# A change to a kernel

A Trainium2 kernel in Tile for eight cores. Each change is traced through the code before it is run; then its result is given, and at the end why.

## The inputs

From the reference program:

~~~python
kernel_name = 'mk_xattn_ffn_d1_seqx_r4_a1f975'
~~~

The reference program's inputs, by name, type and shape, before any split over the cores:

~~~text
x: bfloat16 [4, 512, 512]
ctx_1024: bfloat16 [4, 512, 256]
L0_xattn_Wq: bfloat16 [512, 512]
L0_xattn_bq: bfloat16 [512]
L0_xattn_Wk: bfloat16 [256, 512]
L0_xattn_bk: bfloat16 [512]
L0_xattn_Wv: bfloat16 [256, 512]
L0_xattn_bv: bfloat16 [512]
L0_xattn_Wkv_dca: bfloat16 [256, 1024]
L0_xattn_bkv_dca: bfloat16 [1024]
L0_xattn_qn_w: bfloat16 [32]
L0_xattn_qn_b: bfloat16 [32]
L0_xattn_kn_w: bfloat16 [32]
L0_xattn_kn_b: bfloat16 [32]
L0_xattn_kn_dca_w: bfloat16 [32]
L0_xattn_kn_dca_b: bfloat16 [32]
L0_xattn_Wo: bfloat16 [512, 512]
L0_xattn_bo: bfloat16 [512]
L0_ffn_gate_w: bfloat16 [64, 512]
L0_ffn_w_gate: bfloat16 [64, 352, 512]
L0_ffn_w_up: bfloat16 [64, 352, 512]
L0_ffn_w_down: bfloat16 [64, 512, 352]
L0_ffn_sh_gate: bfloat16 [704, 512]
L0_ffn_sh_up: bfloat16 [704, 512]
L0_ffn_sh_down: bfloat16 [512, 704]
~~~

## The kernel

This version passes the check below. Parts that the changes do not touch are left out, as marked.

~~~python
from contextlib import ExitStack
import concourse.bass as bass
from concourse import mybir
from concourse.masks import make_identity
BF = mybir.dt.bfloat16
F32 = mybir.dt.float32
I32 = mybir.dt.int32
ALU = mybir.AluOpType
ACTF = mybir.ActivationFunctionType
AX = mybir.AxisListType
RG = [list(range(8))]
CORES = ("core_a", "core_b", "hbm")
D, H, HD, NK, NDCA = 512, 16, 32, 496, 16
NE, F, CAP, FS = 8, 352, 384, 704
NT = 16
FT = [(0, 128), (128, 128), (256, 96)]
ST = [(i * 128, min(128, FS - i * 128)) for i in range(6)]
DUMMY = 2048
def input_shard_spec():
    return {
        "x": (("core_a", "core_b"), "hbm", None),
        "ctx_1024": (("core_a", "core_b"), None, None),
        "L0_ffn_w_gate": (CORES, None, None),
        "L0_ffn_w_up": (CORES, None, None),
        "L0_ffn_w_down": (CORES, None, None),
    }
def kernel(tc, ins, outs):
    nc = tc.nc
    out = outs[0]
    V, S, G, PE = nc.vector, nc.scalar, nc.gpsimd, nc.tensor
    A = {k.replace("L0_xattn_", "").replace("L0_ffn_", ""): v for k, v in ins.items()}
    ydram = nc.dram_tensor("ydram", [2048 + CAP, D], BF, kind="Internal")
    xall = nc.dram_tensor("xall", [2048, D], BF, kind="Internal")
    with ExitStack() as es:
        cst = es.enter_context(tc.sbuf_pool(name="cst", bufs=1))
        wts = es.enter_context(tc.sbuf_pool(name="wts", bufs=1))
        ptr = es.enter_context(tc.psum_pool(name="ptr", bufs=2))
        S.preload_act_table_set("natural_log_exp_and_others")
        pid = V.partition_id()
        p1 = es.enter_context(ExitStack())
        stg = p1.enter_context(tc.sbuf_pool(name="stg", bufs=4))
        at = p1.enter_context(tc.sbuf_pool(name="at", bufs=1))
        tmp = p1.enter_context(tc.sbuf_pool(name="tmp", bufs=2))
        pb = p1.enter_context(tc.psum_pool(name="pb", bufs=2))
        cb = at.tile([128, 4, 256], BF, name="cb")
        nc.sync.dma_start(out=cb[:], in_=A["ctx_1024"][0, :, :].rearrange("(a p) d -> p a d", p=128))
        xb = at.tile([128, 2, D], BF, name="xb")
        nc.sync.dma_start(out=xb[:], in_=A["x"][0, :, :].rearrange("(a p) d -> p a d", p=128))
        wkv = at.tile([128, 2, 2, D], BF, name="wkv")
        nc.scalar.dma_start(out=wkv[:, :, 0, :], in_=A["Wk"][:, :].rearrange("(a p) d -> p a d", p=128))
        nc.scalar.dma_start(out=wkv[:, :, 1, :], in_=A["Wv"][:, :].rearrange("(a p) d -> p a d", p=128))
        wq = at.tile([128, 4, D], BF, name="wq")
        nc.sync.dma_start(out=wq[:], in_=A["Wq"][:, :].rearrange("(a p) d -> p a d", p=128))
        aff0 = at.tile([6, 32], BF, name="aff0")
        for i, nm in enumerate(("qn_w", "qn_b", "kn_w", "kn_b", "kn_dca_w", "kn_dca_b")):
            nc.scalar.dma_start(out=aff0[i:i + 1, :], in_=A[nm][:].unsqueeze(0))
        wdc = at.tile([128, 2, 1024], BF, name="wdc")
        nc.scalar.dma_start(out=wdc[:], in_=A["Wkv_dca"][:, :].rearrange("(a p) d -> p a d", p=128))
        ident = cst.tile([128, 128], BF, name="ident")
        make_identity(nc, ident[:])
        brow = at.tile([1, 3072], BF, name="brow")
        for nm, o, n in (("bk", 512, 512), ("bv", 1024, 512), ("bq", 0, 512), ("bkv_dca", 1536, 1024), ("bo", 2560, 512)):
            nc.gpsimd.dma_start(out=brow[:, o:o + n], in_=A[nm][:].unsqueeze(0))
        ones = cst.tile([128, 128], BF, name="ones")
        V.memset(ones[:], 1.0)
        onesr = at.tile([1, 512], BF, name="onesr")
        V.memset(onesr[:], 1.0)
        epsc = cst.tile([128, 2], F32, name="epsc")
        V.memset(epsc[:, 0:1], 1e-5)
        V.memset(epsc[:, 1:2], 1e-6)
        hmn = at.tile([128, 128], BF, name="hmn")
        V.memset(hmn[:], 0.0)
        for r in range(4):
            V.memset(hmn[32 * r:32 * r + 32, 32 * r:32 * r + 32], 1.0 / HD)
        selj = cst.tile([16, 8, 16], BF, name="selj")
        G.memset(selj[:], 1.0)
        G.affine_select(out=selj[:], in_=selj[:], compare_op=ALU.is_equal, fill=0.0, base=0, pattern=[[0, 8], [1, 16]], channel_multiplier=-1)
        bmask = cst.tile([128, 8, 32], BF, name="bmask")
        G.memset(bmask[:], 1.0)
        G.affine_select(out=bmask[:], in_=bmask[:], compare_op=ALU.is_ge, fill=0.0, base=0, pattern=[[-16, 8], [0, 32]], channel_multiplier=1)
        G.affine_select(out=bmask[:], in_=bmask[:], compare_op=ALU.is_ge, fill=0.0, base=15, pattern=[[16, 8], [0, 32]], channel_multiplier=-1)
        dve_only = [False]
        def evac(o, i, k):
            if dve_only[0] or k % 3 < 2:
                V.tensor_copy(o, i)
            else:
                S.copy(o, i)
        cnt = [0]
        def next_evac(o, i):
            evac(o, i, cnt[0])
            cnt[0] += 1
        wgT = wts.tile([128, 4, NE * F], BF, name="wgT")
        wuT = wts.tile([128, 4, NE * F], BF, name="wuT")
        wdT = wts.tile([128, NE, 3, D], BF, name="wdT")
        shT = wts.tile([128, 2, 4, FS], BF, name="shT")
        sdT = wts.tile([128, 6, D], BF, name="sdT")
        def weight_units():
            for i, nm in enumerate(("sh_gate", "sh_up")):
                t = stg.tile([128, 6, D], BF, name="sg")
                nc.sync.dma_start(out=t[:, 0:5, :], in_=A[nm][0:640, :].rearrange("(a p) d -> p a d", p=128))
                nc.sync.dma_start(out=t[:64, 5, :], in_=A[nm][640:704, :])
                for f2 in range(3):
                    n = 256 if f2 < 2 else 192
                    ps = ptr.tile([128, 4, 256], BF, name="tr")
# ... lines 105 to 111 left out
            t = stg.tile([128, 4, FS], BF, name="sg")
            nc.sync.dma_start(out=t[:], in_=A["sh_down"][:, :].rearrange("(a p) f -> p a f", p=128))
            for f2 in range(3):
                ps = ptr.tile([128, 2, 512], BF, name="tr")
# ... lines 116 to 127 left out
            for c in range(4):
                t0, t1 = (0, 6, 12, 18, 22)[c], (0, 6, 12, 18, 22)[c + 1]
                for nm, dst in (("w_gate", wgT), ("w_up", wuT)):
                    t = stg.tile([128, 6, D], BF, name="sg")
                    src = A[nm][:, :, :].flatten_outer_dims()
                    nc.sync.dma_start(out=t[:, 0:t1 - t0, :], in_=src[t0 * 128:t1 * 128, :].rearrange("(a p) d -> p a d", p=128))
                    for tp in range(t0, t1, 2):
                        ps = ptr.tile([128, 4, 256], BF, name="tr")
# ... lines 136 to 140 left out
                t = stg.tile([128, 2, 4, F], BF, name="sg")
                src = A["w_down"][:, :, :].flatten_outer_dims()
                nc.sync.dma_start(out=t[:].rearrange("p e a f -> p (e a) f"), in_=src[c * 1024:(c + 1) * 1024, :].rearrange("(a p) f -> p a f", p=128))
                for e2 in range(2):
                    e = c * 2 + e2
                    ps = ptr.tile([128, 2, 512], BF, name="tr")
# ... lines 147 to 151 left out
                ps = ptr.tile([128, 2, 512], BF, name="tr")
# ... lines 153 to 157 left out
        units = weight_units()
        def pump(n=1):
            for _ in range(n):
                if next(units, "end") == "end":
                    return
        def row_norm(dst, src, eps, f32dst=None):
            st = tmp.tile([128, 2, 6], F32, name="st")
            mv = tmp.tile([128, 2, 2], F32, name="mv")
            for a in range(2):
                V.bn_stats(st[:, a, :], src[:, a, :])
                V.bn_aggr(mv[:, a, :], st[:, a, :])
            rs = tmp.tile([128, 2], F32, name="rs")
            ve = tmp.tile([128, 2], F32, name="ve")
            S.activation(ve[:], mv[:, :, 1], ACTF.Ln, bias=epsc[:, 0:1])
            S.activation(rs[:], ve[:], ACTF.Exp, scale=-0.5)
            for a in range(2):
                V.tensor_scalar(dst[:, a, :], src[:, a, :], mv[:, a, 0:1], rs[:, a:a + 1], ALU.subtract, ALU.mult)
        def transpose_rows(dst, src, k0=0):
            ps = ptr.tile([128, 4, 256], BF, name="tr")
            for a in range(2):
                for k in range(4):
                    PE.transpose(ps[:, k, a * 128:(a + 1) * 128], src[:, a, k * 128:(k + 1) * 128], ident[:])
            evac(dst[:], ps[:], k0)
        def centre(dst, src, groups, eng):
            sm = tmp.tile([src.shape[0], groups], F32, name="csm")
            mn = tmp.tile([src.shape[0], groups], F32, name="cmn")
            V.reduce_sum(sm[:], src, AX.X)
            V.tensor_scalar_mul(mn[:], sm[:], 1.0 / HD)
            m = mn[:]
            if len(src.shape) == 4:
                m = m.rearrange("p (a h) -> p a h", a=src.shape[1]).unsqueeze(3)
            else:
                m = m.unsqueeze(2)
            eng.tensor_tensor(dst, src, m.to_broadcast(list(src.shape)), ALU.subtract)
        cT = at.tile([128, 2, 512], BF, name="cT")
        psc = ptr.tile([128, 2, 512], BF, name="tr")
        for a in range(4):
            for k in range(2):
                PE.transpose(psc[:, k, a * 128:(a + 1) * 128], cb[:, a, k * 128:(k + 1) * 128], ident[:])
        V.tensor_copy(cT[:], psc[:])
        wkv5 = wkv[:].rearrange("p a f (h t d) -> p a (f h) t d", t=2, d=HD)
        wk3 = wkv[:].rearrange("p a f (h t d) -> p (a f h) t d", t=2, d=HD)[:, :, 0, :]
        wkc = at.tile([128, 2, H, HD], BF, name="wkc")
        centre(wkc[:].rearrange("p a h d -> p (a h) d"), wk3, 32, V)
        bkv5 = brow[:, 512:1536].rearrange("o (h t d) -> o h t d", t=2, d=HD)
        bkc = at.tile([1, H, HD], BF, name="bkc")
        centre(bkc[:], bkv5[:, :, 0, :], 16, V)
        xa = at.tile([128, 2, D], BF, name="xa")
        row_norm(xa, xb, 1e-5)
        xaT = at.tile([128, 4, 256], BF, name="xaT")
        transpose_rows(xaT, xa)
        wqc = wq
        centre(wqc[:].rearrange("p a (h d) -> p (a h) d", d=HD), wq[:].rearrange("p a (h d) -> p (a h) d", d=HD), 64, G)
        bqc = brow[:, 0:512].rearrange("o (h d) -> o h d", d=HD)
        centre(bqc, bqc, 16, V)
        aff4 = at.tile([6, 4, 32], BF, name="aff4")
        V.tensor_copy(aff4[:], aff0[:].unsqueeze(1).to_broadcast([6, 4, 32]))
        psa = ptr.tile([128, 6], BF, name="tr")
        PE.transpose(psa[:], aff4[:].rearrange("p a b -> p (a b)"), ident[:6, :6])
        aff = at.tile([128, 6], F32, name="aff")
        V.tensor_copy(aff[:], psa[:])
        sc = float(HD) ** -0.5
        V.tensor_scalar_mul(aff[:, 0:2], aff[:, 0:2], sc)
        vsb = at.tile([128, 4, H, HD + 1], BF, name="vsb")
        G.memset(vsb[:, :, :, HD:HD + 1], 1.0)
        kT = at.tile([128, 4, 512], BF, name="kT")
        G.memset(kT[:, :, NK:512], 0.0)
        qT = at.tile([128, 4, 256], BF, name="qT")
        def head_norm(dst, ps, pv, n, ac):
            sq = tmp.tile([128, 512], BF, name="hsq")
            S.square(sq[:, :n], ps)
            PE.matmul(pv, hmn[:], sq[:, :n], start=True, stop=True)
            rs = tmp.tile([128, 512], F32, name="hrs")
            S.activation(rs[:, :n], pv, ACTF.Ln, bias=epsc[:, 1:2])
            S.activation(rs[:, :n], rs[:, :n], ACTF.Exp, scale=-0.5)
            kn = tmp.tile([128, 512], BF, name="hkn")
            V.scalar_tensor_tensor(kn[:, :n], ps, aff[:, ac:ac + 1], rs[:, :n], ALU.mult, ALU.mult)
            return kn
        for b in range(4):
            ps = pb.tile([128, 2, 512], F32, name="big")
            for k in range(2):
                PE.matmul(ps[:, 0, :], wkc[:, k, 4 * b:4 * b + 4, :], cT[:, k, :], start=(k == 0), stop=False)
            PE.matmul(ps[:, 0, :], bkc[:, 4 * b:4 * b + 4, :], onesr[:], start=False, stop=True)
            kn = head_norm(None, ps[:, 0, :], ps[:, 1, :], 512, 2)
            V.tensor_scalar(kT[:, b, 0:NK], kn[:, 0:NK], aff[:, 3:4], None, ALU.add)
            pump(1)
        for b2 in range(2):
            ps = pb.tile([128, 2, 512], F32, name="big")
            for j in range(2):
                b = b2 * 2 + j
                o = ps[:, 0, j * 256:(j + 1) * 256]
                for k in range(4):
                    PE.matmul(o, wqc[:, k, b * 128:(b + 1) * 128], xaT[:, k, :], start=(k == 0), stop=False)
                PE.matmul(o, bqc[:, 4 * b:4 * b + 4, :], onesr[:, :256], start=False, stop=True)
            qn = head_norm(None, ps[:, 0, :], ps[:, 1, :], 512, 0)
            V.tensor_scalar(qT[:, 2 * b2:2 * b2 + 2, :], qn[:].rearrange("p (b t) -> p b t", b=2), aff[:, 1:2], None, ALU.add)
            pump(1)
        for kt in range(4):
            np_ = 128 if kt < 3 else NK - 384
            ps = pb.tile([128, 512], F32, name="sm")
            for k in range(2):
                PE.matmul(ps[:np_, :], cT[:, k, kt * 128:kt * 128 + np_], wkv5[:, k, :, 1, :], start=(k == 0), stop=False)
            PE.matmul(ps[:np_, :], ones[0:1, :np_], bkv5[:, :, 1, :], start=False, stop=True)
            S.copy(vsb[:np_, kt, :, 0:HD], ps[:np_, :].rearrange("p (h d) -> p h d", d=HD))
            pump(1)
        sqk = at.tile([128, 4, 512], BF, name="sqk")
        sqq = at.tile([128, 4, 256], BF, name="sqq")
        G.tensor_tensor(sqk[:], kT[:], kT[:], ALU.mult)
        G.tensor_tensor(sqq[:], qT[:], qT[:], ALU.mult)
        pn = pb.tile([128, 96], F32, name="sm")
        hs4 = hmn[:].rearrange("p (r d) -> p r d", d=HD)[:, :, 0]
        for b in range(4):
            for a in range(2):
                PE.matmul(pn[:, (a * 4 + b) * 4:(a * 4 + b) * 4 + 4], sqq[:, b, a * 128:(a + 1) * 128], hs4, start=True, stop=True)
            for kt in range(4):
                PE.matmul(pn[:, 32 + (kt * 4 + b) * 4:36 + (kt * 4 + b) * 4], sqk[:, b, kt * 128:(kt + 1) * 128], hs4, start=True, stop=True)
        mx = tmp.tile([128, 2], BF, name="mx")
        V.reduce_max(mx[:, 0:1], pn[:, 0:32], AX.X)
        V.reduce_max(mx[:, 1:2], pn[:, 32:96], AX.X)
        pmx = ptr.tile([1, 2, 128], BF, name="tr")
        for i in range(2):
            PE.transpose(pmx[:, i, :], mx[:, i:i + 1], ident[:])
        m2 = tmp.tile([1, 2], F32, name="m2")
        V.reduce_max(m2[:], pmx[:], AX.X)
        flag = at.tile([1, 1], I32, name="flag")
        V.tensor_scalar(flag[:], m2[:, 0:1], m2[:, 1:2], 70.0 * 70.0 / 1024.0, ALU.mult, ALU.is_gt)
        wdk = wdc[:, :, 0:512].rearrange("p a (h d) -> p a h d", d=HD)
        centre(wdk, wdk, 32, G)
        wdcc = wdc
        bdc = brow[:, 1536:2048].rearrange("o (h d) -> o h d", d=HD)
        centre(bdc, bdc, 16, V)
        psd = pb.tile([128, 2, 512], F32, name="big")
        for b in range(4):
            for k in range(2):
                PE.matmul(psd[:, 0, b * 16:(b + 1) * 16], wdcc[:, k, b * 128:(b + 1) * 128], cT[:, k, NK:512], start=(k == 0), stop=False)
            PE.matmul(psd[:, 0, b * 16:(b + 1) * 16], bdc[:, 4 * b:4 * b + 4, :], onesr[:, :16], start=False, stop=True)
        kdn = head_norm(None, psd[:, 0, :64], psd[:, 1, :64], 64, 4)
        bdk = at.tile([128, 4, 4, 16], BF, name="bdk")
        G.memset(bdk[:], 0.0)
        for r in range(4):
            V.tensor_scalar(bdk[32 * r:32 * r + 32, :, r, :], kdn[32 * r:32 * r + 32, :64].rearrange("p (b j) -> p b j", j=16), aff[32 * r:32 * r + 32, 5:6], None, ALU.add)
        psv0 = pb.tile([16, 512], F32, name="sm")
        for k in range(2):
            PE.matmul(psv0[:], cT[:, k, NK:512], wdc[:, k, 512:1024], start=(k == 0), stop=False)
        PE.matmul(psv0[:], ones[0:1, :16], brow[:, 2048:2560], start=False, stop=True)
        vd = at.tile([16, 512], BF, name="vd")
        S.copy(vd[:], psv0[:])
        bdv = at.tile([128, 2, 8, HD], BF, name="bdv")
        psv = pb.tile([128, 2, 256], F32, name="sm")
        for hf in range(2):
            PE.matmul(psv[:, hf, :], selj[:].rearrange("j h k -> j (h k)"), vd[:, hf * 256:(hf + 1) * 256], start=True, stop=True)
        for hf in range(2):
            V.tensor_tensor(bdv[:, hf, :, :], psv[:, hf, :].rearrange("p (h d) -> p h d", d=HD), bmask[:], ALU.mult)
        pss = pb.tile([128, 2, 256], F32, name="sm")
        for a in range(2):
            for b in range(4):
                PE.matmul(pss[:, a, b * 64:(b + 1) * 64], qT[:, b, a * 128:(a + 1) * 128], bdk[:, b, :, :], start=True, stop=True)
        sd3 = pss[:].rearrange("p a (h j) -> p (a h) j", j=16)
        md = tmp.tile([128, 32], F32, name="md")
        V.reduce_max(md[:], sd3, AX.X)
        sd = tmp.tile([128, 32, 16], F32, name="hrs")
        V.tensor_tensor(sd[:], sd3, md[:].unsqueeze(2).to_broadcast([128, 32, 16]), ALU.subtract)
        ed = tmp.tile([128, 32, 16], F32, name="hrs")
        S.activation(ed[:], sd[:], ACTF.Exp)
        zd = tmp.tile([128, 32], F32, name="zd")
        V.reduce_sum(zd[:], ed[:], AX.X)
        rd = tmp.tile([128, 32], F32, name="rd")
        V.reciprocal(rd[:], zd[:])
        pd = tmp.tile([128, 32, 16], BF, name="hkn")
        V.tensor_tensor(pd[:], ed[:], rd[:].unsqueeze(2).to_broadcast([128, 32, 16]), ALU.mult)
        pst = ptr.tile([128, 4, 128], BF, name="tr")
        pdT = at.tile([128, 4, 128], BF, name="pdT")
        for g in range(4):
            PE.transpose(pst[:, g, :], pd[:, g * 8:(g + 1) * 8, :], ident[:])
        V.tensor_copy(pdT[:], pst[:])
        cxd = at.tile([128, 2, 512], F32, name="cxd")
        psx = pb.tile([128, 2, 512], F32, name="big")
        for a in range(2):
            for hf in range(2):
                PE.matmul(psx[:, a, hf * 256:(hf + 1) * 256], pdT[:, a * 2 + hf, :], bdv[:, hf, :, :], start=True, stop=True)
        S.copy(cxd[:], psx[:])
        utri = cst.tile([128, 128], BF, name="utri")
        G.memset(utri[:], 1.0)
        G.affine_select(out=utri[:], in_=utri[:], compare_op=ALU.is_gt, fill=0.0, base=0, pattern=[[1, 128]], channel_multiplier=-1)
        iot = cst.tile([128, 128], BF, name="iot")
        G.iota(iot[:], pattern=[[1, 128]], base=0, channel_multiplier=0, allow_small_or_imprecise_dtypes=True)
        pcol = cst.tile([128, 1], F32, name="pcol")
        G.iota(pcol[:], pattern=[[0, 1]], base=0, channel_multiplier=1, allow_small_or_imprecise_dtypes=True)
        tcon = cst.tile([128, NT, NE, 3], BF, name="tcon")
        G.iota(tcon[:].rearrange("p t e j -> p t (e j)"), pattern=[[1, NT], [0, NE * 3]], base=1, channel_multiplier=0, allow_small_or_imprecise_dtypes=True)
        dumo = cst.tile([128, 3], F32, name="dumo")
        G.iota(dumo[:], pattern=[[128, 3]], base=DUMMY + 128, channel_multiplier=1, allow_small_or_imprecise_dtypes=True)
        zero = cst.tile([128, 1, D], BF, name="zero")
        G.memset(zero[:], 0.0)
        wo = at.tile([128, 4, D], BF, name="wo")
        nc.sync.dma_start(out=wo[:], in_=A["Wo"][:, :].rearrange("(a p) d -> p a d", p=128))
        gw = at.tile([64, D], BF, name="gw")
        nc.sync.dma_start(out=gw[:], in_=A["gate_w"][:, :])
        ctx = at.tile([128, 2, D], BF, name="wkc")
        dve_only[0] = True
        def pv_head(po, ptl, h):
            for a in range(2):
                for kt in range(4):
                    np_ = 128 if kt < 3 else NK - 384
                    PE.matmul(po[a][:, h % 8, :], ptl[:np_, kt, a * 128:(a + 1) * 128], vsb[:np_, kt, h, :], start=(kt == 0), stop=(kt == 3))
        def finish(po, hh):
            for a in range(2):
                rz = tmp.tile([128, 8], F32, name="rz")
                V.reciprocal(rz[:], po[a][:, :, HD])
                cm = tmp.tile([128, 8, HD], F32, name="cm")
                V.tensor_tensor(cm[:], po[a][:, :, 0:HD], rz[:].unsqueeze(2).to_broadcast([128, 8, HD]), ALU.mult)
                V.tensor_tensor(ctx[:, a, hh * 256:(hh + 1) * 256], cm[:].rearrange("p h d -> p (h d)"), cxd[:, a, hh * 256:(hh + 1) * 256], ALU.add)
        prev = None
        po = None
        for h in range(H):
            ps = pb.tile([128, 4, 256], F32, name="big")
            r = 32 * (h % 4)
            for kt in range(4):
                PE.matmul(ps[:, kt, :], kT[r:r + 32, h // 4, kt * 128:(kt + 1) * 128], qT[r:r + 32, h // 4, :], start=True, stop=True)
            ptl = tmp.tile([128, 4, 256], BF, name="ptl")
            S.activation(ptl[:], ps[:], ACTF.Exp)
            pump(1 + h % 2)
            if prev is not None:
                if prev[1] % 8 == 0:
                    po = [pb.tile([128, 8, HD + 1], F32, name="sm") for _ in range(2)]
# ... lines 383 to 386 left out
        pv_head(po, *prev)
        finish(po, 1)
        dve_only[0] = False
        unsafe = nc.values_load(flag[0:1, 0:1], min_val=0, max_val=1)
        with tc.If(unsafe != 0):
            sel = at.tile([128, 4, 128], BF, name="sel")
            nm = at.tile([128, 2, H], F32, name="nm")
            for a in range(2):
                for hp in range(8):
                    ps = pb.tile([128, 2, 512], F32, name="big")
                    for i in range(2):
                        h = hp * 2 + i
                        r = 32 * (h % 4)
                        PE.matmul(ps[:, i, 0:NK], qT[r:r + 32, h // 4, a * 128:(a + 1) * 128], kT[r:r + 32, h // 4, 0:NK], start=True, stop=True)
                    V.tensor_reduce(nm[:, a, hp * 2:hp * 2 + 2], ps[:, :, 0:NK], AX.X, ALU.max, negate=True)
            nmb = at.tile([128, 2, 4, 32], BF, name="nmb")
            G.memset(nmb[:, :, :, H:32], 0.0)
            for a in range(2):
                V.tensor_copy(nmb[:, a, :, 0:H], nm[:, a, :].unsqueeze(1).to_broadcast([128, 4, H]))
            pst = ptr.tile([128, 256], BF, name="tr")
            for a in range(2):
                PE.transpose(pst[:, a * 128:(a + 1) * 128], nmb[:, a, :, :], ident[:])
            nmT = at.tile([128, 256], BF, name="nmT")
            V.tensor_copy(nmT[:], pst[:])
            for h in range(H):
                if h % 8 == 0:
                    po = [pb.tile([128, 8, HD + 1], F32, name="sm") for _ in range(2)]
                r = 32 * (h % 4)
                if h % 4 == 0:
                    for r2 in range(4):
                        V.tensor_copy(sel[32 * r2:32 * r2 + 32, r2, :], ident[32 * r2:32 * r2 + 32, 32 * r2 + h + r2:32 * r2 + h + r2 + 1].to_broadcast([32, 128]))
                ps = pb.tile([128, 4, 256], F32, name="big")
                for kt in range(4):
                    PE.matmul(ps[:, kt, :], kT[r:r + 32, h // 4, kt * 128:(kt + 1) * 128], qT[r:r + 32, h // 4, :], start=True, stop=False)
                    PE.matmul(ps[:, kt, :], sel[r:r + 32, h % 4, :], nmT[r:r + 32, :], start=False, stop=True)
                ptl = tmp.tile([128, 4, 256], BF, name="ptl")
                S.activation(ptl[:], ps[:], ACTF.Exp)
                pv_head(po, ptl, h)
                if h % 8 == 7:
                    finish(po, h // 8)
        cxT = at.tile([128, 4, 256], BF, name="xaT")
        transpose_rows(cxT, ctx)
        x1 = wts.tile([128, 2, D], F32, name="x1")
        for a in range(2):
            ps = pb.tile([128, 512], F32, name="sm")
            for k in range(4):
                PE.matmul(ps[:], cxT[:, k, a * 128:(a + 1) * 128], wo[:, k, :], start=(k == 0), stop=False)
            PE.matmul(ps[:], ones[0:1, :], brow[:, 2560:3072], start=False, stop=True)
            V.tensor_tensor(x1[:, a, :], ps[:], xb[:, a, :], ALU.add)
        xn = at.tile([128, 2, D], F32, name="wdc")
        row_norm(xn, x1, 1e-5)
        xh = wts.tile([128, 2, D], BF, name="xh")
        V.tensor_copy(xh[:], xn[:])
        xl = at.tile([128, 2, D], BF, name="cb")
        V.tensor_tensor(xl[:], xn[:], xh[:], ALU.subtract)
        xhT = wts.tile([128, 4, 256], BF, name="xhT")
        transpose_rows(xhT, xh)
        xlT = at.tile([128, 4, 256], BF, name="xa")
        transpose_rows(xlT, xl, 3)
        gT = at.tile([128, 4, 64], BF, name="gT")
        pst = ptr.tile([128, 4, 64], BF, name="tr")
        for k in range(4):
            PE.transpose(pst[:, k, :], gw[:, k * 128:(k + 1) * 128], ident[:64, :64])
        V.tensor_copy(gT[:], pst[:])
        w2 = wts.tile([128, 2, 64], BF, name="w2")
        for a in range(2):
            ps = pb.tile([128, 64], F32, name="sm")
# ... lines 454 to 456 left out
            lg = tmp.tile([128, 64], F32, name="lg")
            V.tensor_copy(lg[:], ps[:])
            m8 = tmp.tile([128, 8], F32, name="m8")
            V.max(m8[:], lg[:])
            nmx = tmp.tile([128, 1], F32, name="nmx")
            V.tensor_scalar_mul(nmx[:], m8[:, 0:1], -1.0)
            e = tmp.tile([128, 64], F32, name="e")
            zz = tmp.tile([128, 1], F32, name="zz")
            S.activation(e[:], lg[:], ACTF.Exp, bias=nmx[:], accum_out=zz[:])
            V.tensor_scalar_max(e[:], e[:], 1e-30)
            em = tmp.tile([128, 64], F32, name="em")
            s6 = tmp.tile([128, 1], F32, name="s6")
            V.scalar_tensor_tensor(em[:], lg[:], m8[:, 5:6], e[:], ALU.is_ge, ALU.mult, accum_out=s6[:])
            dn = tmp.tile([128, 1], F32, name="dn")
            V.scalar_tensor_tensor(dn[:], zz[:], 1e-20, s6[:], ALU.mult, ALU.add)
            rn = tmp.tile([128, 1], F32, name="rn")
            V.reciprocal(rn[:], dn[:])
            V.tensor_scalar_mul(w2[:, a, :], em[:], rn[:])
        wall = wts.tile([128, 8, 2, 64], BF, name="wall")
# ... lines 476 to 490 left out
        wc = ls.tile([128, NT, NE], BF, name="wc")
        V.tensor_copy(wc[:], wall[:].rearrange("p r a f -> p (r a) f")[:, :, bass.ds(pid * 8, 8)])
        mk = ls.tile([128, NT, NE], BF, name="mk")
        V.tensor_scalar(mk[:], wc[:], 0.0, None, ALU.is_gt)
        pp = pf.tile([128, NT, NE], F32, name="o")
# ... lines 496 to 499 left out
        pos = ls.tile([128, NT, NE], F32, name="pos")
        V.tensor_copy(pos[:], pp[:])
        vm = ls.tile([128, NT, NE], BF, name="vm")
        V.scalar_tensor_tensor(vm[:], pos[:], float(CAP), mk[:], ALU.is_lt, ALU.mult)
        j1 = ls.tile([128, NT, NE], F32, name="j1")
        V.tensor_scalar(j1[:], pos[:], 128.0, None, ALU.is_ge)
        jf = ls.tile([128, NT, NE], F32, name="jf")
        V.scalar_tensor_tensor(jf[:], pos[:], 256.0, j1[:], ALU.is_ge, ALU.add)
        pm = ls.tile([128, NT, NE], F32, name="pm")
        V.scalar_tensor_tensor(pm[:], jf[:], -128.0, pos[:], ALU.mult, ALU.add)
        V.scalar_tensor_tensor(pm[:], pm[:], 1.0, vm[:], ALU.add, ALU.mult)
        pmd = ls.tile([128, NT, NE, 2], BF, name="pmd")
        V.tensor_scalar(pmd[:], pm[:].unsqueeze(3).to_broadcast([128, NT, NE, 2]), 1.0, None, ALU.subtract)
        R = ls.tile([128, NT, NE, 3, 3], BF, name="R")
        bj = ls.tile([128, NT, NE, 3], BF, name="bj")
# ... lines 515 to 519 left out
        base = ls.tile([128, 2, D], F32, name="base")
        hs = ls.tile([128, 6, 256], BF, name="hs")
        for f in range(6):
            f0, fn = ST[f]
            pg = pf.tile([128, CAP], F32, name="g")
            pu = pf.tile([128, CAP], F32, name="u")
# ... lines 526 to 529 left out
            sg = lt.tile([128, CAP], BF, name="sgl")
            S.activation(sg[:fn, :256], pg[:fn, :256], ACTF.Silu)
            V.tensor_tensor(hs[:fn, f, :], pu[:fn, :256], sg[:fn, :256], ALU.mult)
        for a in range(2):
            po_ = pf.tile([128, 512], F32, name="o")
# ... lines 535 to 539 left out
        def make_list(e):
            oh = lt.tile([128, NT, 64, 2], BF, name="oh")
            V.tensor_tensor(oh[:], iot[:].rearrange("p (s b) -> p s b", b=2).unsqueeze(1).to_broadcast([128, NT, 64, 2]),
                            pmd[:, :, e, :].unsqueeze(2).to_broadcast([128, NT, 64, 2]), ALU.is_equal)
            pl = pf.tile([128, 9], F32, name="o")
            for t in range(NT):
                PE.matmul(pl[:], oh[:, t, :, :], R[:, t, e, :, :], start=(t == 0), stop=(t == NT - 1))
            L = ls.tile([128, 3, 3], F32, name=f"L{e}")
            V.tensor_copy(L[:].rearrange("p a b -> p (a b)"), pl[:])
            idf = lt.tile([128, 3], F32, name="idf")
            V.scalar_tensor_tensor(idf[:], L[:, 1, :], 128.0, L[:, 0, :], ALU.mult, ALU.add)
            gi = lt.tile([128, 3], I32, name="gi")
            V.tensor_scalar(gi[:], idf[:], 128.0, 0.0, ALU.subtract, ALU.max)
            emp = lt.tile([128, 3], F32, name="emp")
            V.scalar_tensor_tensor(emp[:], L[:, 1, :], 0.0, dumo[:], ALU.is_equal, ALU.mult)
            si = ls.tile([128, 3], I32, name=f"si{e}")
            V.scalar_tensor_tensor(si[:], idf[:], -128.0, emp[:], ALU.add, ALU.add)
            xg = lg_.tile([128, 3, D], BF, name="xg")
# ... lines 558 to 561 left out
        def make_xT(e):
            L, si, xg = lst[e]
            xgT = lt.tile([128, 4, CAP], BF, name="xgT")
            ps = ptr.tile([128, 4, 256], BF, name="tr")
# ... lines 566 to 569 left out
            ps = ptr.tile([128, 4, 128], BF, name="tr")
# ... lines 571 to 574 left out
        def gate_up(e):
            xgT = xts[e]
            hT = lt.tile([128, 3, CAP], BF, name="hT")
            for m, (f0, fn) in enumerate(FT):
                pg = pf.tile([128, CAP], F32, name="g")
                pu = pf.tile([128, CAP], F32, name="u")
# ... lines 581 to 585 left out
                sg = lt.tile([128, CAP], BF, name="sgl")
# ... lines 587 to 589 left out
        def down(e, hT):
            L, si, xg = lst[e]
            eo = lt.tile([128, 3, D], BF, name="eo")
            grp = f"sc{e}"
            for j in range(3):
                po_ = pf.tile([128, 512], F32, name="o")
                for m, (f0, fn) in enumerate(FT):
                    PE.matmul(po_[:], hT[:fn, m, j * 128:(j + 1) * 128], wdT[:fn, e, m, :], start=(m == 0), stop=(m == 2))
                S.activation(eo[:, j, :], po_[:], ACTF.Copy, scale=L[:, 2, j:j + 1])
                i = G.indirect_dma_start(out=ydram[:], out_offset=bass.IndirectOffsetOnAxis(ap=si[:, j:j + 1], axis=0), in_=eo[:, j, :], in_offset=None, compute_op=ALU.add)
                tc.declare_no_dep(i.ins, group=grp, reason="rows of one expert are distinct") if j else None
                tc.add_to_no_dep_group(grp, i.ins)
# ... lines 602 to 615 left out
        y8 = ls.tile([128, 8, 2, D], BF, name="y8")
# ... lines 617 to 620 left out
        fin = ls.tile([128, 2, D], BF, name="fin")
        for a in range(2):
            po_ = pf.tile([128, 512], F32, name="o")
# ... lines 624 to 626 left out
        fall = ls.tile([128, 8, 2, D], BF, name="fall")
# ... lines 628 to 633 left out
~~~

## The check

Each version is built for the chip and then run in the instruction-level simulator with its race detector on. The run must end, and the outputs must be finite and agree with the reference within bounds. A version can fail by a data race, a semaphore race, a deadlock, NaN or inf, wrong values, a read of memory that it has not written, or a refusal by the build. The simulator fills memory that was never written with NaN and refuses most reads of bytes that still belong to an earlier tile. Tile gives a tile its slot at its first write; tiles of one tag take their slots in the order in which the code first writes them, while other ready work may be reordered; a deadlock over slots is found when the kernel is built.

## Change 1, to the kernel above

~~~diff
--- before.py
+++ after.py
@@ -42,25 +42,29 @@
         at = p1.enter_context(tc.sbuf_pool(name="at", bufs=1))
         tmp = p1.enter_context(tc.sbuf_pool(name="tmp", bufs=2))
         pb = p1.enter_context(tc.psum_pool(name="pb", bufs=2))
+        brow = at.tile([1, 3072], BF, name="brow")
+        def load_bias(eng, nm, o, n):
+            eng.dma_start(out=brow[:, o:o + n], in_=A[nm][:].unsqueeze(0))
         cb = at.tile([128, 4, 256], BF, name="cb")
+        load_bias(nc.sync, "bk", 512, 512)
+        load_bias(nc.sync, "bv", 1024, 512)
         nc.sync.dma_start(out=cb[:], in_=A["ctx_1024"][0, :, :].rearrange("(a p) d -> p a d", p=128))
         xb = at.tile([128, 2, D], BF, name="xb")
         nc.sync.dma_start(out=xb[:], in_=A["x"][0, :, :].rearrange("(a p) d -> p a d", p=128))
         wkv = at.tile([128, 2, 2, D], BF, name="wkv")
         nc.scalar.dma_start(out=wkv[:, :, 0, :], in_=A["Wk"][:, :].rearrange("(a p) d -> p a d", p=128))
         nc.scalar.dma_start(out=wkv[:, :, 1, :], in_=A["Wv"][:, :].rearrange("(a p) d -> p a d", p=128))
+        load_bias(nc.scalar, "bq", 0, 512)
         wq = at.tile([128, 4, D], BF, name="wq")
         nc.sync.dma_start(out=wq[:], in_=A["Wq"][:, :].rearrange("(a p) d -> p a d", p=128))
         aff0 = at.tile([6, 32], BF, name="aff0")
         for i, nm in enumerate(("qn_w", "qn_b", "kn_w", "kn_b", "kn_dca_w", "kn_dca_b")):
             nc.scalar.dma_start(out=aff0[i:i + 1, :], in_=A[nm][:].unsqueeze(0))
+        load_bias(nc.scalar, "bkv_dca", 1536, 1024)
         wdc = at.tile([128, 2, 1024], BF, name="wdc")
         nc.scalar.dma_start(out=wdc[:], in_=A["Wkv_dca"][:, :].rearrange("(a p) d -> p a d", p=128))
         ident = cst.tile([128, 128], BF, name="ident")
         make_identity(nc, ident[:])
-        brow = at.tile([1, 3072], BF, name="brow")
-        for nm, o, n in (("bk", 512, 512), ("bv", 1024, 512), ("bq", 0, 512), ("bkv_dca", 1536, 1024), ("bo", 2560, 512)):
-            nc.gpsimd.dma_start(out=brow[:, o:o + n], in_=A[nm][:].unsqueeze(0))
         ones = cst.tile([128, 128], BF, name="ones")
         V.memset(ones[:], 1.0)
         onesr = at.tile([1, 512], BF, name="onesr")
@@ -222,7 +226,8 @@
         G.memset(vsb[:, :, :, HD:HD + 1], 1.0)
         kT = at.tile([128, 4, 512], BF, name="kT")
         G.memset(kT[:, :, NK:512], 0.0)
-        qT = at.tile([128, 4, 256], BF, name="qT")
+        qm = at.tile([128, 4, 4, 256], BF, name="qm")
+        G.memset(qm[:], 0.0)
         def head_norm(dst, ps, pv, n, ac):
             sq = tmp.tile([128, 512], BF, name="hsq")
             S.square(sq[:, :n], ps)
@@ -250,7 +255,9 @@
                     PE.matmul(o, wqc[:, k, b * 128:(b + 1) * 128], xaT[:, k, :], start=(k == 0), stop=False)
                 PE.matmul(o, bqc[:, 4 * b:4 * b + 4, :], onesr[:, :256], start=False, stop=True)
             qn = head_norm(None, ps[:, 0, :], ps[:, 1, :], 512, 0)
-            V.tensor_scalar(qT[:, 2 * b2:2 * b2 + 2, :], qn[:].rearrange("p (b t) -> p b t", b=2), aff[:, 1:2], None, ALU.add)
+            for r in range(4):
+                rr = slice(32 * r, 32 * r + 32)
+                V.tensor_scalar(qm[rr, 2 * b2:2 * b2 + 2, r, :], qn[rr, :].rearrange("p (b t) -> p b t", b=2), aff[rr, 1:2], None, ALU.add)
             pump(1)
         for kt in range(4):
             np_ = 128 if kt < 3 else NK - 384
@@ -260,82 +267,106 @@
             PE.matmul(ps[:np_, :], ones[0:1, :np_], bkv5[:, :, 1, :], start=False, stop=True)
             S.copy(vsb[:np_, kt, :, 0:HD], ps[:np_, :].rearrange("p (h d) -> p h d", d=HD))
             pump(1)
-        sqk = at.tile([128, 4, 512], BF, name="sqk")
-        sqq = at.tile([128, 4, 256], BF, name="sqq")
-        G.tensor_tensor(sqk[:], kT[:], kT[:], ALU.mult)
-        G.tensor_tensor(sqq[:], qT[:], qT[:], ALU.mult)
-        pn = pb.tile([128, 96], F32, name="sm")
-        hs4 = hmn[:].rearrange("p (r d) -> p r d", d=HD)[:, :, 0]
-        for b in range(4):
-            for a in range(2):
-                PE.matmul(pn[:, (a * 4 + b) * 4:(a * 4 + b) * 4 + 4], sqq[:, b, a * 128:(a + 1) * 128], hs4, start=True, stop=True)
-            for kt in range(4):
-                PE.matmul(pn[:, 32 + (kt * 4 + b) * 4:36 + (kt * 4 + b) * 4], sqk[:, b, kt * 128:(kt + 1) * 128], hs4, start=True, stop=True)
-        mx = tmp.tile([128, 2], BF, name="mx")
-        V.reduce_max(mx[:, 0:1], pn[:, 0:32], AX.X)
-        V.reduce_max(mx[:, 1:2], pn[:, 32:96], AX.X)
-        pmx = ptr.tile([1, 2, 128], BF, name="tr")
-        for i in range(2):
-            PE.transpose(pmx[:, i, :], mx[:, i:i + 1], ident[:])
-        m2 = tmp.tile([1, 2], F32, name="m2")
-        V.reduce_max(m2[:], pmx[:], AX.X)
         flag = at.tile([1, 1], I32, name="flag")
-        V.tensor_scalar(flag[:], m2[:, 0:1], m2[:, 1:2], 70.0 * 70.0 / 1024.0, ALU.mult, ALU.is_gt)
-        wdk = wdc[:, :, 0:512].rearrange("p a (h d) -> p a h d", d=HD)
-        centre(wdk, wdk, 32, G)
-        wdcc = wdc
-        bdc = brow[:, 1536:2048].rearrange("o (h d) -> o h d", d=HD)
-        centre(bdc, bdc, 16, V)
-        psd = pb.tile([128, 2, 512], F32, name="big")
-        for b in range(4):
+        cxd = at.tile([128, 2, 512], F32, name="cxd")
+        def side_work():
+            wdk = wdc[:, :, 0:512].rearrange("p a (h d) -> p a h d", d=HD)
+            centre(wdk, wdk, 32, G)
+            wdcc = wdc
+            bdc = brow[:, 1536:2048].rearrange("o (h d) -> o h d", d=HD)
+            centre(bdc, bdc, 16, V)
+            yield
+            psd = pb.tile([128, 2, 512], F32, name="big")
+            for b in range(4):
+                for k in range(2):
+                    PE.matmul(psd[:, 0, b * 16:(b + 1) * 16], wdcc[:, k, b * 128:(b + 1) * 128], cT[:, k, NK:512], start=(k == 0), stop=False)
+                PE.matmul(psd[:, 0, b * 16:(b + 1) * 16], bdc[:, 4 * b:4 * b + 4, :], onesr[:, :16], start=False, stop=True)
+            psv0 = pb.tile([16, 512], F32, name="sm")
             for k in range(2):
-                PE.matmul(psd[:, 0, b * 16:(b + 1) * 16], wdcc[:, k, b * 128:(b + 1) * 128], cT[:, k, NK:512], start=(k == 0), stop=False)
-            PE.matmul(psd[:, 0, b * 16:(b + 1) * 16], bdc[:, 4 * b:4 * b + 4, :], onesr[:, :16], start=False, stop=True)
-        kdn = head_norm(None, psd[:, 0, :64], psd[:, 1, :64], 64, 4)
-        bdk = at.tile([128, 4, 4, 16], BF, name="bdk")
-        G.memset(bdk[:], 0.0)
-        for r in range(4):
-            V.tensor_scalar(bdk[32 * r:32 * r + 32, :, r, :], kdn[32 * r:32 * r + 32, :64].rearrange("p (b j) -> p b j", j=16), aff[32 * r:32 * r + 32, 5:6], None, ALU.add)
-        psv0 = pb.tile([16, 512], F32, name="sm")
-        for k in range(2):
-            PE.matmul(psv0[:], cT[:, k, NK:512], wdc[:, k, 512:1024], start=(k == 0), stop=False)
-        PE.matmul(psv0[:], ones[0:1, :16], brow[:, 2048:2560], start=False, stop=True)
-        vd = at.tile([16, 512], BF, name="vd")
-        S.copy(vd[:], psv0[:])
-        bdv = at.tile([128, 2, 8, HD], BF, name="bdv")
-        psv = pb.tile([128, 2, 256], F32, name="sm")
-        for hf in range(2):
-            PE.matmul(psv[:, hf, :], selj[:].rearrange("j h k -> j (h k)"), vd[:, hf * 256:(hf + 1) * 256], start=True, stop=True)
-        for hf in range(2):
-            V.tensor_tensor(bdv[:, hf, :, :], psv[:, hf, :].rearrange("p (h d) -> p h d", d=HD), bmask[:], ALU.mult)
-        pss = pb.tile([128, 2, 256], F32, name="sm")
-        for a in range(2):
+                PE.matmul(psv0[:], cT[:, k, NK:512], wdc[:, k, 512:1024], start=(k == 0), stop=False)
+            PE.matmul(psv0[:], ones[0:1, :16], brow[:, 2048:2560], start=False, stop=True)
+            vd = at.tile([16, 512], BF, name="vd")
+            V.tensor_copy(vd[:], psv0[:])
+            sqd = tmp.tile([128, 64], BF, name="sqd")
+            S.square(sqd[:], psd[:, 0, :64])
+            yield
+            PE.matmul(psd[:, 1, :64], hmn[:], sqd[:], start=True, stop=True)
+            rsd = tmp.tile([128, 64], F32, name="rsd")
+            S.activation(rsd[:], psd[:, 1, :64], ACTF.Ln, bias=epsc[:, 1:2])
+            S.activation(rsd[:], rsd[:], ACTF.Exp, scale=-0.5)
+            kdn = tmp.tile([128, 64], BF, name="kdn")
+            V.scalar_tensor_tensor(kdn[:], psd[:, 0, :64], aff[:, 4:5], rsd[:], ALU.mult, ALU.mult)
+            bdk = at.tile([128, 4, 4, 16], BF, name="bdk")
+            G.memset(bdk[:], 0.0)
+            for r in range(4):
+                V.tensor_scalar(bdk[32 * r:32 * r + 32, :, r, :], kdn[32 * r:32 * r + 32, :64].rearrange("p (b j) -> p b j", j=16), aff[32 * r:32 * r + 32, 5:6], None, ALU.add)
+            bdv = at.tile([128, 2, 8, HD], BF, name="bdv")
+            psv = pb.tile([128, 2, 256], F32, name="sm")
+            for hf in range(2):
+                PE.matmul(psv[:, hf, :], selj[:].rearrange("j h k -> j (h k)"), vd[:, hf * 256:(hf + 1) * 256], start=True, stop=True)
+            for hf in range(2):
+                V.tensor_tensor(bdv[:, hf, :, :], psv[:, hf, :].rearrange("p (h d) -> p h d", d=HD), bmask[:], ALU.mult)
+            yield
+            pss = pb.tile([128, 2, 256], F32, name="sm")
+            for a in range(2):
+                for b in range(4):
+                    for r in range(4):
+                        PE.matmul(pss[:, a, b * 64 + r * 16:b * 64 + (r + 1) * 16], qm[:, b, r, a * 128:(a + 1) * 128], bdk[:, b, r, :], start=True, stop=True)
+            sd3 = pss[:].rearrange("p a (h j) -> p (a h) j", j=16)
+            yield
+            md = tmp.tile([128, 32], F32, name="md")
+            V.reduce_max(md[:], sd3, AX.X)
+            sd = tmp.tile([128, 32, 16], F32, name="hrs")
+            V.tensor_tensor(sd[:], sd3, md[:].unsqueeze(2).to_broadcast([128, 32, 16]), ALU.subtract)
+            ed = tmp.tile([128, 32, 16], F32, name="hrs")
+            S.activation(ed[:], sd[:], ACTF.Exp)
+            zd = tmp.tile([128, 32], F32, name="zd")
+            V.reduce_sum(zd[:], ed[:], AX.X)
+            rd = tmp.tile([128, 32], F32, name="rd")
+            V.reciprocal(rd[:], zd[:])
+            pd = tmp.tile([128, 32, 16], BF, name="hkn")
+            V.tensor_tensor(pd[:], ed[:], rd[:].unsqueeze(2).to_broadcast([128, 32, 16]), ALU.mult)
+            yield
+            pst = ptr.tile([128, 4, 128], BF, name="tr")
+            pdT = at.tile([128, 4, 128], BF, name="pdT")
+            for g in range(4):
+                PE.transpose(pst[:, g, :], pd[:, g * 8:(g + 1) * 8, :], ident[:])
+            V.tensor_copy(pdT[:], pst[:])
+            yield
+            psx = pb.tile([128, 2, 512], F32, name="big")
+            for a in range(2):
+                for hf in range(2):
+                    PE.matmul(psx[:, a, hf * 256:(hf + 1) * 256], pdT[:, a * 2 + hf, :], bdv[:, hf, :, :], start=True, stop=True)
+            V.tensor_copy(cxd[:], psx[:])
+            yield
+            sqk = at.tile([128, 4, 512], BF, name="wq")
+            sqq = at.tile([128, 4, 256], BF, name="cb")
+            G.tensor_tensor(sqk[:], kT[:], kT[:], ALU.mult)
+            for r in range(4):
+                rr = slice(32 * r, 32 * r + 32)
+                G.tensor_tensor(sqq[rr], qm[rr, :, r, :], qm[rr, :, r, :], ALU.mult)
+            yield
+            pn = pb.tile([128, 96], F32, name="sm")
+            hs4 = hmn[:].rearrange("p (r d) -> p r d", d=HD)[:, :, 0]
             for b in range(4):
-                PE.matmul(pss[:, a, b * 64:(b + 1) * 64], qT[:, b, a * 128:(a + 1) * 128], bdk[:, b, :, :], start=True, stop=True)
-        sd3 = pss[:].rearrange("p a (h j) -> p (a h) j", j=16)
-        md = tmp.tile([128, 32], F32, name="md")
-        V.reduce_max(md[:], sd3, AX.X)
-        sd = tmp.tile([128, 32, 16], F32, name="hrs")
-        V.tensor_tensor(sd[:], sd3, md[:].unsqueeze(2).to_broadcast([128, 32, 16]), ALU.subtract)
-        ed = tmp.tile([128, 32, 16], F32, name="hrs")
-        S.activation(ed[:], sd[:], ACTF.Exp)
-        zd = tmp.tile([128, 32], F32, name="zd")
-        V.reduce_sum(zd[:], ed[:], AX.X)
-        rd = tmp.tile([128, 32], F32, name="rd")
-        V.reciprocal(rd[:], zd[:])
-        pd = tmp.tile([128, 32, 16], BF, name="hkn")
-        V.tensor_tensor(pd[:], ed[:], rd[:].unsqueeze(2).to_broadcast([128, 32, 16]), ALU.mult)
-        pst = ptr.tile([128, 4, 128], BF, name="tr")
-        pdT = at.tile([128, 4, 128], BF, name="pdT")
-        for g in range(4):
-            PE.transpose(pst[:, g, :], pd[:, g * 8:(g + 1) * 8, :], ident[:])
-        V.tensor_copy(pdT[:], pst[:])
-        cxd = at.tile([128, 2, 512], F32, name="cxd")
-        psx = pb.tile([128, 2, 512], F32, name="big")
-        for a in range(2):
-            for hf in range(2):
-                PE.matmul(psx[:, a, hf * 256:(hf + 1) * 256], pdT[:, a * 2 + hf, :], bdv[:, hf, :, :], start=True, stop=True)
-        S.copy(cxd[:], psx[:])
+                for a in range(2):
+                    PE.matmul(pn[:, (a * 4 + b) * 4:(a * 4 + b) * 4 + 4], sqq[:, b, a * 128:(a + 1) * 128], hs4, start=True, stop=True)
+                for kt in range(4):
+                    PE.matmul(pn[:, 32 + (kt * 4 + b) * 4:36 + (kt * 4 + b) * 4], sqk[:, b, kt * 128:(kt + 1) * 128], hs4, start=True, stop=True)
+            yield
+            mx = tmp.tile([128, 2], BF, name="mx")
+            V.reduce_max(mx[:, 0:1], pn[:, 0:32], AX.X)
+            V.reduce_max(mx[:, 1:2], pn[:, 32:96], AX.X)
+            yield
+            pmx = ptr.tile([1, 2, 128], BF, name="tr")
+            for i in range(2):
+                PE.transpose(pmx[:, i, :], mx[:, i:i + 1], ident[:])
+            yield
+            m2 = tmp.tile([1, 2], F32, name="m2")
+            V.reduce_max(m2[:], pmx[:], AX.X)
+            V.tensor_scalar(flag[:], m2[:, 0:1], m2[:, 1:2], 70.0 * 70.0 / 1024.0, ALU.mult, ALU.is_gt)
+            yield
+        side = side_work()
         utri = cst.tile([128, 128], BF, name="utri")
         G.memset(utri[:], 1.0)
         G.affine_select(out=utri[:], in_=utri[:], compare_op=ALU.is_gt, fill=0.0, base=0, pattern=[[1, 128]], channel_multiplier=-1)
@@ -351,6 +382,7 @@
         G.memset(zero[:], 0.0)
         wo = at.tile([128, 4, D], BF, name="wo")
         nc.sync.dma_start(out=wo[:], in_=A["Wo"][:, :].rearrange("(a p) d -> p a d", p=128))
+        load_bias(nc.sync, "bo", 2560, 512)
         gw = at.tile([64, D], BF, name="gw")
         nc.sync.dma_start(out=gw[:], in_=A["gate_w"][:, :])
         ctx = at.tile([128, 2, D], BF, name="wkc")
@@ -371,11 +403,11 @@
         po = None
         for h in range(H):
             ps = pb.tile([128, 4, 256], F32, name="big")
-            r = 32 * (h % 4)
             for kt in range(4):
-                PE.matmul(ps[:, kt, :], kT[r:r + 32, h // 4, kt * 128:(kt + 1) * 128], qT[r:r + 32, h // 4, :], start=True, stop=True)
+                PE.matmul(ps[:, kt, :], kT[:, h // 4, kt * 128:(kt + 1) * 128], qm[:, h // 4, h % 4, :], start=True, stop=True)
             ptl = tmp.tile([128, 4, 256], BF, name="ptl")
             S.activation(ptl[:], ps[:], ACTF.Exp)
+            next(side, None)
             pump(1 + h % 2)
             if prev is not None:
                 if prev[1] % 8 == 0:
@@ -384,41 +416,35 @@
                 if prev[1] % 8 == 7:
                     finish(po, prev[1] // 8)
             prev = (ptl, h)
+        for _ in side:
+            pass
         pv_head(po, *prev)
         finish(po, 1)
         dve_only[0] = False
         unsafe = nc.values_load(flag[0:1, 0:1], min_val=0, max_val=1)
         with tc.If(unsafe != 0):
-            sel = at.tile([128, 4, 128], BF, name="sel")
-            nm = at.tile([128, 2, H], F32, name="nm")
+            nm = at.tile([128, 2, H], BF, name="nm")
             for a in range(2):
                 for hp in range(8):
                     ps = pb.tile([128, 2, 512], F32, name="big")
                     for i in range(2):
                         h = hp * 2 + i
-                        r = 32 * (h % 4)
-                        PE.matmul(ps[:, i, 0:NK], qT[r:r + 32, h // 4, a * 128:(a + 1) * 128], kT[r:r + 32, h // 4, 0:NK], start=True, stop=True)
+                        PE.matmul(ps[:, i, 0:NK], qm[:, h // 4, h % 4, a * 128:(a + 1) * 128], kT[:, h // 4, 0:NK], start=True, stop=True)
                     V.tensor_reduce(nm[:, a, hp * 2:hp * 2 + 2], ps[:, :, 0:NK], AX.X, ALU.max, negate=True)
-            nmb = at.tile([128, 2, 4, 32], BF, name="nmb")
-            G.memset(nmb[:, :, :, H:32], 0.0)
-            for a in range(2):
-                V.tensor_copy(nmb[:, a, :, 0:H], nm[:, a, :].unsqueeze(1).to_broadcast([128, 4, H]))
-            pst = ptr.tile([128, 256], BF, name="tr")
-            for a in range(2):
-                PE.transpose(pst[:, a * 128:(a + 1) * 128], nmb[:, a, :, :], ident[:])
-            nmT = at.tile([128, 256], BF, name="nmT")
+            pst = ptr.tile([16, 256], BF, name="tr")
+            for a in range(2):
+                PE.transpose(pst[:, a * 128:(a + 1) * 128], nm[:, a, :], ident[:])
+            nmT = at.tile([16, 256], BF, name="nmT")
             V.tensor_copy(nmT[:], pst[:])
+            sel = at.tile([16, 16, 128], BF, name="xa")
+            V.tensor_copy(sel[:], ident[0:16, 0:16].unsqueeze(2).to_broadcast([16, 16, 128]))
             for h in range(H):
                 if h % 8 == 0:
                     po = [pb.tile([128, 8, HD + 1], F32, name="sm") for _ in range(2)]
-                r = 32 * (h % 4)
-                if h % 4 == 0:
-                    for r2 in range(4):
-                        V.tensor_copy(sel[32 * r2:32 * r2 + 32, r2, :], ident[32 * r2:32 * r2 + 32, 32 * r2 + h + r2:32 * r2 + h + r2 + 1].to_broadcast([32, 128]))
                 ps = pb.tile([128, 4, 256], F32, name="big")
                 for kt in range(4):
-                    PE.matmul(ps[:, kt, :], kT[r:r + 32, h // 4, kt * 128:(kt + 1) * 128], qT[r:r + 32, h // 4, :], start=True, stop=False)
-                    PE.matmul(ps[:, kt, :], sel[r:r + 32, h % 4, :], nmT[r:r + 32, :], start=False, stop=True)
+                    PE.matmul(ps[:, kt, :], kT[:, h // 4, kt * 128:(kt + 1) * 128], qm[:, h // 4, h % 4, :], start=True, stop=False)
+                    PE.matmul(ps[:, kt, :], sel[:, h, :], nmT[:], start=False, stop=True)
                 ptl = tmp.tile([128, 4, 256], BF, name="ptl")
                 S.activation(ptl[:], ps[:], ACTF.Exp)
                 pv_head(po, ptl, h)
~~~

### Trace

1. Hunks in order.
 - `brow` is created earlier. Its five bias rows move from `nc.gpsimd` to `nc.sync`/`nc.scalar`, with `bo` loaded after `wo`.
 - `qT` [128,4,256] becomes `qm` [128,4,4,256], zeroed by `G.memset` and filled per 32-partition group.
 - The norm check and the DCA branch move into the generator `side_work()`. It uses `pb` tags "big" (`psd`, `psx`) and "sm" (`psv0`, `psv`, `pss`, `pn`), and `ptr` tag "tr" (`pst`, `pmx`). `sqk` takes tag "wq" and `sqq` takes tag "cb".
 - The head loop contracts over 128 partitions with `qm` and calls `next(side, None)` once per head.
 - `for _ in side` drains the generator after the loop.
 - The `If` body uses 16-row `nm`, `nmT` and `sel`, with `sel` on tag "xa".

2. Biases. `bk` goes to 512:1024, `bv` to 1024:1536, `bq` to 0:512, `bkv_dca` to 1536:2560 and `bo` to 2560:3072. Together these fill all 3072 columns. `centre(bkc[:], bkv5...)` and the other readers come later in code and name the same tile, so they depend on the loads. No cast or accumulation appears beyond what the destination and source dtypes already imply. The external dtype is bf16 if the other sync loads into BF tiles are plain copies, and `xb` and `cb` are loaded on sync in the same way. Closed.

3. `qm`. For r=0, rows 0:32 of `qm[rr, 2*b2:2*b2+2, 0, :]` get qn rows 0:32; for r=3, rows 96:128 do. Everything else is zero from the memset. For head h the product `kT[:, h//4, ...]` with `qm[:, h//4, h%4, :]` adds only zeros from the other three heads. `kT` is fully written: 0:496 by the K loop and 496:512 by the memset. The value is the same as before.

4. `pss`. Columns `b*64 + r*16` are head 4b+r, which matches the old layout of `bdk[:, b, :, :]`. The extra rows of `bdk[:, b, r, :]` are zero, as are those of `qm`. Values agree.

5. Reused "at" tags. `sqk` is 4·512·2 = 4096 bytes, the size of `wq`, whose last reads are the Q matmuls. `sqq` is 2048 bytes, as is `cb`, last read by the `psc` transposes. `xl` follows `sqq` on "cb". `sel` raises "xa" from 2048 to 4096 bytes. `qm` adds 6144 bytes while 6144 bytes of separate `sqk`/`sqq` go away, so growth is small. Closed.

6. PSUM slots. "big" is 4096 bytes, two banks, times 2 bufs, giving 4 banks. "sm" is one bank times 2, and "tr" is one bank times 2. That is 8 in all, which is every bank that the Trainium skill gives to a partition. Tag "sm" therefore has exactly two slots, and "big" two.

7. Run of the head loop on "sm". `next(side, None)` stands before the `po` lines.
 - h=0: step 1 of the generator, the centring only. `prev` is None.
 - h=1: step 2 writes `psd` (big) and `psv0` (sm), and `V.tensor_copy(vd[:], psv0[:])` frees `psv0`. Then `prev[1] % 8 == 0` holds, and `po = [pb.tile([128, 8, HD + 1], F32, name="sm") for _ in range(2)]` takes both "sm" slots. Line 383 is left out, but `po` is the pair that `pv_head` accumulates for heads 0 to 7 before `finish`, as the closing `pv_head(po, *prev)` shows for the last head.
 - h=2: step 3 wants `psv = pb.tile([128, 2, 256], F32, name="sm")`. Both slots belong to `po`.
 - h=8: `prev[1] % 8 == 7` first holds (prev is head 7), and `finish(po, 0)` makes the last reads of this `po`.

 So `psv` can be written only after `finish` has read one of the `po` tiles, which needs `pv_head` of head 7.

8. Question: can the scheduler simply delay `psv` and let the heads run on? Other ready work may pass. `psd` has no need of `psv`: `S.square`, the `hmn` matmul, the `Ln` and `kdn` all run without it, so `psd` is released. Heads 2 to 6 take "big" slots in turn: ps2, ps3, ps4, ps5, ps6. Each is freed by `S.activation(ptl[:], ps[:], ACTF.Exp)`, and `ptl` is freed by `pv_head`. Nothing is stuck yet.

9. Question: does `finish` hold `po` while it waits for `cxd`? The reads of `po` are `V.reciprocal(rz[:], po[a][:, :, HD])` and the product into `cm`. `cm` has two slots for a=0 and a=1, so both `po` tiles could be read before the `cxd` adds. This edge alone would not close a loop.

10. Continue to h=6. Generator steps by head are: h=3 `pss` (sm), h=4 softmax to `pd`, h=5 `pst`/`pdT`, h=6 `psx = pb.tile([128, 2, 512], F32, name="big")`. In code order the "big" tiles are ps6, `psx`, ps7. Tiles of one tag are first written in that order, so ps7 cannot be first written before `psx`.
 - First write of `psx`: the matmul `pdT[:, a * 2 + hf, :], bdv[:, hf, :, :]`.
 - `bdv` is made from `psv`. `pdT` is made from `pd`, and that from `pss`, which comes after `psv` on tag "sm".
 - `psv` needs a slot of `po`.
 - `po` is released after `pv_head` of head 7 and the reads in `finish`.
 - `pv_head` of head 7 reads `ptl` of head 7, made by the Exp from ps7.
 - ps7 is first written after `psx`.

 The chain returns to its start: `psx` waits for `psv`, `psv` for `po`, `po` for ps7, ps7 for `psx`. No free second "big" slot helps, because the order within the tag is what blocks ps7.

11. Does "tr" offer a way out or a second obstacle? `pst` at h=5 also waits for `pd`, so later `pump` transposes on "tr" stall behind it. That adds stalled work and does not break the ring. In the old code all of the DCA work and the `pn` check finished before the first `po`, so "sm" was free for them.

12. Remaining places. `pn` at h=8 also precedes `finish(po, 0)`, so it too queues for "sm" while `po` is held; this repeats step 7. In the `If`, `nm` [128,16] transposes to `pst` [16,256], and `sel[:, h, :]` has row h all ones, so it adds row h of `nmT`. Those values are right. `flag` is written at generator step 12 (h=11), before `values_load`.

13. Weighing. Layouts, biases and tag reuse close. The slot cycle in steps 7 and 10 holds on every schedule that keeps first-write order within a tag, and it is met while the build assigns slots, before any value is computed. The forecast is a deadlock found at build.

Verdict before the run: it deadlocks (chance of passing: 4 in 100).

### Result

The version deadlocked.

~~~text
concourse.bass_interp.DeadlockException: Deadlock detected!
Tile sm_586 (needed by I-587, InstMatmult from kernel.py::306) is waiting for a slot of tag 'sm' (without tag= or offset=, a tile's tag is its name) of pool 'pb' (bufs=2); all of that tag's slots are held by sm_556, sm_557.
Tile sg_1012 (needed by I-1013, InstDMACopy from kernel.py::137) is waiting for a slot of tag 'sg' (without tag= or offset=, a tile's tag is its name) of pool 'stg' (bufs=4); all of that tag's slots are held by sg_698, sg_773, sg_867, sg_947.
If the tiles on a line above must be live at the same time, raise bufs= for their tag or give some of them another tag.
Core 0, ins I-588, InstMatmult from kernel.py::306 deadlocked waiting for instruction I-587, InstMatmult from kernel.py::306 to start in instruction I-588
Core 0, ins I-589, InstTensorTensor from kernel.py::308 deadlocked waiting for instruction I-588, InstMatmult from kernel.py::306 to complete in instruction I-589
Core 0, ins I-589, InstTensorTensor from kernel.py::308 deadlocked waiting for instruction I-587, InstMatmult from kernel.py::306 to complete in instruction I-589
Core 0, ins I-590, InstTensorTensor from kernel.py::308 deadlocked waiting for instruction I-589, InstTensorTensor from kernel.py::308 to start in instruction I-590
Core 0, ins I-619, InstMatmult from kernel.py::314 deadlocked waiting for instruction I-587, InstMatmult from kernel.py::306 to start in instruction I-619
Core 0, ins I-620, InstMatmult from kernel.py::314 deadlocked waiting for instruction I-619, InstMatmult from kernel.py::314 to start in instruction I-620
Core 0, ins I-620, InstMatmult from kernel.py::314 deadlocked waiting for instruction I-587, InstMatmult from kernel.py::306 to start in instruction I-620
Core 0, ins I-621, InstMatmult from kernel.py::314 deadlocked waiting for instruction I-587, InstMatmult from /op
~~~

## Trying a fix

Steps 7, 10 and 12 found this: `sm_586` is `psv`, needed by I-587; `sm_556` and `sm_557` are the `po` pair. `pss` and `pn` make the same slip. All three need slots outside "sm"; PSUM is full, so they must share "big", whose head tiles turn over at each Exp.

~~~diff
--- before.py
+++ after.py
@@ -302,5 +302,5 @@
                 V.tensor_scalar(bdk[32 * r:32 * r + 32, :, r, :], kdn[32 * r:32 * r + 32, :64].rearrange("p (b j) -> p b j", j=16), aff[32 * r:32 * r + 32, 5:6], None, ALU.add)
             bdv = at.tile([128, 2, 8, HD], BF, name="bdv")
-            psv = pb.tile([128, 2, 256], F32, name="sm")
+            psv = pb.tile([128, 2, 256], F32, name="big")
             for hf in range(2):
                 PE.matmul(psv[:, hf, :], selj[:].rearrange("j h k -> j (h k)"), vd[:, hf * 256:(hf + 1) * 256], start=True, stop=True)
@@ -308,5 +308,5 @@
                 V.tensor_tensor(bdv[:, hf, :, :], psv[:, hf, :].rearrange("p (h d) -> p h d", d=HD), bmask[:], ALU.mult)
             yield
-            pss = pb.tile([128, 2, 256], F32, name="sm")
+            pss = pb.tile([128, 2, 256], F32, name="big")
             for a in range(2):
                 for b in range(4):
@@ -347,5 +347,5 @@
                 G.tensor_tensor(sqq[rr], qm[rr, :, r, :], qm[rr, :, r, :], ALU.mult)
             yield
-            pn = pb.tile([128, 96], F32, name="sm")
+            pn = pb.tile([128, 96], F32, name="big")
             hs4 = hmn[:].rearrange("p (r d) -> p r d", d=HD)[:, :, 0]
             for b in range(4):
~~~

The "big" order becomes `psd`, ps2, `psv`, ps3, `pss`, ps4, with `psx` after ps6 and `pn` after ps8. Each side tile's last reads need no later "big" tile, and at most one side tile stays live across a head tile's first write. `psv0` is read before `po` starts. PSUM stays at 8 banks and SBUF does not grow. The main risk is a fault hidden by the deadlock, such as in the left-out weight transposes on "tr". Chance of passing: 85 in 100.

The patched version passed the check.

The pass confirms that `psv`, `pss` and `pn` on "big" leave no slot cycle; the patched version was not run on a chip. This cures the fault, keeps the interleaving and places the first writes of `psv`, `pss` and `pn` in the same order as those of the head tiles. "All three need slots outside" is too strong: nothing before `finish(po, 0)` needs `pn`. "They must share" too: each fits a "tr" slot. "`psv0` is read before `po` starts" is forced only for the second `po` tile.

## Why change 1 failed

Tiles of one tag are first written in code order, a rule that the check states. A side tile may wait for `po` only if nothing that releases `po` comes behind that tile or its results. `psv` and `pss` break this, because `psx` needs both and stands ahead of head 7's scores under "big". Before the change, all of this work stood before the head loop, ahead of the first `po`. The build finds the cycle while it orders the instructions.

On a chip. The build stops while the instructions are being ordered, so no program exists and nothing reaches a chip.

The trace in hindsight. The forecast was right. Steps 7 and 10 decided it and hold: the slot wait of `psv` and the ring through `psx`. The message prints the wait for `po`, while the "big" link comes from the code and, for the place of `pv_head` in the loop, likely from left-out lines. `psx` at h=6, `pn` at h=8, `flag` at h=11 and the total of 4 + 2 + 2 banks recount as written. Step 12 likens `pn` to step 7, but that wait alone closes no ring. Step 1 calls `nm` 16-row, but it is [128, 2, 16]; only `nmT` and `sel` have 16 rows. Step 2 rested on an "if" about the bias dtype; the patched version passed with the same loads. Step 11 fits the blocked 'sg' load, likely a follower.

To carry over. When side work is interleaved into a loop whose accumulators hold all slots of a tag across many trips, list each side tile's tag and follow whether releasing the accumulators depends on that side tile, be it through data or through the first-write order of any tag.
